# A change to a kernel

A Trainium2 kernel in Tile for eight cores. Each change is traced through the code before it is run; then its result is given, and at the end why.

## The inputs

From the reference program:

~~~python
kernel_name = 'mk_xattn_ffn_d2_seqx_r4_b75a77'
~~~

The reference program's inputs, by name, type and shape, before any split over the cores:

~~~text
x: bfloat16 [16, 256, 256]
ctx_1024: bfloat16 [16, 256, 256]
L0_ffn_gate_w: bfloat16 [256, 8]
L0_ffn_gate_b: bfloat16 [8]
L0_ffn_w1: bfloat16 [8, 256, 1024]
L0_ffn_b1: bfloat16 [8, 1024]
L0_ffn_w2: bfloat16 [8, 1024, 256]
L0_ffn_b2: bfloat16 [8, 256]
L1_xattn_w_q: bfloat16 [256, 256]
L1_xattn_w_kv: bfloat16 [512, 256]
L1_xattn_w_out: bfloat16 [256, 256]
L1_xattn_b_out: bfloat16 [256]
L1_ffn_w1: bfloat16 [1024, 256]
L1_ffn_b1: bfloat16 [1024]
L1_ffn_w2: bfloat16 [256, 1024]
L1_ffn_b2: bfloat16 [256]
~~~

## The kernel

This version passes the check below.

~~~python
import ml_dtypes
import numpy as np
from concourse import mybir
F32 = mybir.dt.float32
BF16 = mybir.dt.bfloat16
U32 = mybir.dt.uint32
F16 = mybir.dt.float16
ACTF = mybir.ActivationFunctionType
OP = mybir.AluOpType
AX = mybir.AxisListType
H, DK, D, E, FF, HID = 16, 16, 256, 8, 1024, 1024
EPS = 1e-5
def input_shard_spec():
    every = ("core_a", "core_b", "hbm")
    return {"x": (every, None, None), "ctx_1024": (every, None, None)}
def kernel(tc, ins, outs):
    nc = tc.nc
    V, S, G, T = nc.vector, nc.scalar, nc.gpsimd, nc.tensor
    out = outs[0]
    from contextlib import ExitStack
    with ExitStack() as stack:
        cpool = stack.enter_context(tc.tile_pool(name="consts", bufs=1))
        wk = stack.enter_context(tc.tile_pool(name="work", bufs=2))
        ps = stack.enter_context(tc.psum_pool(name="psum", bufs=1))
        def const(shape, dt, name):
            return cpool.tile(shape, dt, name=name)
        xf = ins["x"][:, :, :].flatten_outer_dims()
        cf = ins["ctx_1024"][:, :, :].flatten_outer_dims()
        xsb = const([128, 4, D], BF16, "xsb")
        csb = const([128, 4, D], BF16, "csb")
        ctxT = const([128, 2, 512], BF16, "ctxT")
        wqT = const([128, 2, D], BF16, "wqT")
        wkvT = const([128, 2, 2 * D], BF16, "wkvT")
        woT = const([128, 2, D], BF16, "woT")
        w1fT = const([128, 2, HID], BF16, "w1fT")
        w2fT = const([128, 8, D], BF16, "w2fT")
        b1T = const([128, 1, 64], BF16, "b1T")
        par = (np.arange(128) // 16) % 2
        cst = np.concatenate([np.stack([1.0 - par, par], 1), np.tile(np.arange(8.0), (128, 1)),
                              np.full((128, 4), -0.5)], 1).astype(np.float32)
        cst_t = nc.inline_tensor(cst, name="c_misc")
        ident_t = nc.inline_tensor(np.eye(128).astype(ml_dtypes.bfloat16), name="c_ident")
        cm = const([128, 14], F32, "cm")
        pmask, iota8, mhalf = cm[:, 0:2], cm[:, 2:10], cm[:, 10:14]
        identb = const([128, 128], BF16, "identb")
        gw = const([128, 2, E], BF16, "gw")
        gb = const([128, E], BF16, "gb")
        b2e = const([E, D], BF16, "b2e")
        bo = const([128, D], BF16, "bo")
        b2f = const([128, D], BF16, "b2f")
        b1f = const([128, 8], BF16, "b1f")
        w1_sb = [const([128, 2, FF], BF16, f"w1_{e}") for e in range(E)]
        w2_sb = [const([128, 8, D], BF16, f"w2_{e}") for e in range(E)]
        v0 = const([128, 4, H, 17], BF16, "v0")
        v1 = const([128, 4, H, 17], BF16, "v1")
        zero = const([128, 512], BF16, "zero")
        def load_expert(e):
            nc.sync.dma_start(out=w1_sb[e][:], in_=ins["L0_ffn_w1"][e, :, :].rearrange("(c p) f -> p c f", p=128))
            nc.sync.dma_start(out=w2_sb[e][:], in_=ins["L0_ffn_w2"][e, :, :].rearrange("(c p) d -> p c d", p=128))
        def load_rows(q, dst, src, hb):
            q.dma_start(out=dst[:, 2 * hb:2 * hb + 2, :],
                        in_=src[hb * 256:(hb + 1) * 256, :].rearrange("(b p) d -> p b d", p=128))
        load_rows(nc.scalar, xsb, xf, 0)
        nc.sync.dma_start_transpose(out=ctxT[:], in_=cf)
        nc.scalar.dma_start(out=cm[:], in_=cst_t[:])
        nc.scalar.dma_start(out=identb[:], in_=ident_t[:])
        load_rows(nc.scalar, csb, cf, 0)
        load_rows(nc.scalar, xsb, xf, 1)
        load_rows(nc.scalar, csb, cf, 1)
        nc.sync.dma_start_transpose(out=wkvT[:], in_=ins["L1_xattn_w_kv"][:, :])
        nc.sync.dma_start_transpose(out=wqT[:], in_=ins["L1_xattn_w_q"][:, :])
        nc.scalar.dma_start(out=gw[:], in_=ins["L0_ffn_gate_w"][:, :].rearrange("(c p) e -> p c e", p=128))
        nc.scalar.dma_start(out=gb[:], in_=ins["L0_ffn_gate_b"][:].partition_broadcast(128))
        nc.sync.dma_start_transpose(out=b1T[:], in_=ins["L0_ffn_b1"][:, :].rearrange("e (c p) -> (e c) p", p=128))
        load_expert(0)
        load_expert(1)
        nc.sync.dma_start(out=b2e[:], in_=ins["L0_ffn_b2"][:, :])
        nc.sync.dma_start(out=bo[:], in_=ins["L1_xattn_b_out"][:].partition_broadcast(128))
        nc.sync.dma_start(out=b2f[:], in_=ins["L1_ffn_b2"][:].partition_broadcast(128))
        nc.sync.dma_start(out=b1f[:], in_=ins["L1_ffn_b1"][:].rearrange("(c p) -> p c", p=128))
        for e in range(2, E):
            load_expert(e)
        nc.sync.dma_start_transpose(out=woT[:], in_=ins["L1_xattn_w_out"][:, :])
        nc.sync.dma_start_transpose(out=w1fT[:], in_=ins["L1_ffn_w1"][:, :])
        nc.sync.dma_start_transpose(out=w2fT[:], in_=ins["L1_ffn_w2"][:, :])
        x1 = const([128, 4, D], F32, "x1")
        acc = const([128, 4, D], F32, "acc")
        x3 = x1
        send = const([128, 4, D], BF16, "send")
        k1T = const([128, 2, 512], BF16, "k1T")
        w2q = const([128, 8, D], BF16, "w2q")
        bqh = const([128, D], F16, "bqh")
        b1c = const([128, 64], F32, "b1c")
        b1fc = const([128, 8], F32, "b1fc")
        def mm(shape, dt=F32):
            return ps.tile(shape, dt, name="mm", tag="mm", bufs=2)
        def layernorm(src, nb, dst):
            st = wk.tile([128, nb, 6], F32, name="st", tag="st")
            mv = wk.tile([128, nb, 2], F32, name="mv", tag="mv")
            for i in range(nb):
                V.bn_stats(out=st[:, i, :], in_=src[:, i, :])
                V.bn_aggr(out=mv[:, i, :], in_=st[:, i, :])
            rs = wk.tile([128, nb], F32, name="rs", tag="rs")
            G.tensor_scalar(out=rs[:], in0=mv[:, :, 1], scalar1=EPS, scalar2=None, op0=OP.add)
            G.tensor_tensor(out=rs[:], in0=rs[:], in1=mhalf[:, :nb], op=OP.pow)
            for i in range(nb):
                V.tensor_scalar(out=dst[:, i, :], in0=src[:, i, :], scalar1=mv[:, i, 0:1], scalar2=rs[:, i:i + 1],
                                op0=OP.subtract, op1=OP.mult)
        def transposes(src, nb):
            t = mm([128, 1024], BF16)
            for c in range(2):
                for i in range(nb):
                    o = (c * nb + i) * 128
                    T.transpose(t[:, o:o + 128], src[:, i, c * 128:(c + 1) * 128], identb[:])
            return t[:, :2 * nb * 128].rearrange("p (c n) -> p c n", c=2)
        def masked(psrc, qm):
            for c in range(2):
                for k in range(2):
                    if c == 0:
                        V.tensor_scalar(out=qm[c][:, k, :], in0=psrc[:, c, :], scalar1=pmask[:, k:k + 1],
                                        scalar2=None, op0=OP.mult)
                    else:
                        S.activation(out=qm[c][:, k, :], in_=psrc[:, c, :], func=ACTF.Copy, scale=pmask[:, k:k + 1])
        def qtiles(nq):
            return [wk.tile([128, 2, nq], BF16, name=f"qm{c}", tag=f"qm{c}") for c in range(2)]
        def quant43(src, dst, n, nonneg):
            u = wk.tile([128, n], F32, name="fq_u", tag="fqu")
            s = wk.tile([128, n], F32, name="fq_s", tag="fqs")
            q = wk.tile([128, n], BF16, name="fq_q", tag="fqq")
            mag = src
            if not nonneg:
                V.scalar_tensor_tensor(out=u[:], in0=src, scalar=-1.0, in1=src, op0=OP.mult, op1=OP.max)
                mag = u[:]
            V.tensor_scalar(out=u[:], in0=mag, scalar1=2.0 ** -6, scalar2=2.0 ** 20, op0=OP.max, op1=OP.mult)
            V.tensor_tensor(out=s[:], in0=src, in1=u[:], op=OP.add)
            V.tensor_tensor(out=q[:], in0=s[:], in1=u[:], op=OP.subtract)
            V.tensor_scalar(out=dst, in0=q[:], scalar1=2.0 ** 120, scalar2=2.0 ** -120, op0=OP.mult, op1=OP.mult)
        def attention(qm, kT, vaug, b0, nb, avs):
            nq = nb * 128
            kc, vb = (b0 // 2) * 256, (b0 // 2) * 2
            units = [(c, rp, kb) for c in range(2) for rp in range(2) for kb in range(2)]
            exs = {}
            def qk(u):
                c, rp, kb = units[u]
                sc = ps.tile([128, 2, 512], F32, name="sc", tag="sc", bufs=2)
                for j in range(2):
                    r = (2 * rp + j) * 32
                    T.matmul(sc[:, j, :2 * nq], lhsT=kT[r:r + 32, c, kc + kb * 128:kc + kb * 128 + 128],
                             rhs=qm[c][r:r + 32, :, :], start=True, stop=True)
                ex = wk.tile([128, 2, 512], BF16, name="ex", tag="ex", bufs=3)
                S.activation(out=ex[:, :, :2 * nq], in_=sc[:, :, :2 * nq], func=ACTF.Exp, scale=0.25)
                exs[u] = ex
            def av(u):
                c, rp, kb = units[u]
                ex = exs.pop(u)
                if u == 0:
                    for i in range(nb):
                        avs.append(ps.tile([128, H * 17], F32, name=f"av{i}", tag="av", bufs=2))
                for j in range(2):
                    for par in range(2):
                        h = c * 8 + (2 * rp + j) * 2 + par
                        for i in range(nb):
                            T.matmul(avs[i][:, h * 17:(h + 1) * 17],
                                     lhsT=ex[:, j, par * nq + i * 128:par * nq + (i + 1) * 128],
                                     rhs=vaug[:, vb + kb, h, :], start=(u == 0 and j == 0 and par == 0),
                                     stop=(u == 7 and j == 1 and par == 1), skip_group_check=True)
            steps = [lambda: qk(0)]
            for u in range(8):
                if u < 7:
                    steps.append(lambda u=u: qk(u + 1))
                steps.append(lambda u=u: av(u))
            return steps
        def normalize(av, dst):
            a = av[:].rearrange("p (h d) -> p h d", d=17)
            rc = wk.tile([128, H, 1], F32, name="rc", tag="rc")
            V.reciprocal(out=rc[:], in_=a[:, :, 16:17])
            V.tensor_tensor(out=dst, in0=a[:, :, 0:16], in1=rc[:].to_broadcast([128, H, 16]), op=OP.mult)
        def attn0(g):
            b0, nb = 2 * g, 2
            xn = wk.tile([128, nb, D], BF16, name="xn", tag="xn")
            layernorm(xsb[:, b0:b0 + nb, :], nb, xn)
            qm = qtiles(nb * 128)
            avs = []
            def begin():
                masked(transposes(xn, nb), qm)
            def end():
                for i in range(nb):
                    nrm = wk.tile([128, H, 16], F32, name="nrm", tag="nrm")
                    normalize(avs[i], nrm[:])
                    V.tensor_tensor(out=x1[:, b0 + i, :], in0=nrm[:].rearrange("p h d -> p (h d)"),
                                    in1=xsb[:, b0 + i, :], op=OP.add)
            return [begin], attention(qm, ctxT, v0, b0, nb, avs), [end]
        def prep_kv():
            def kstep(oc):
                p = mm([128, 512])
                for c in range(2):
                    T.matmul(p[:], lhsT=wkvT[:, c, oc * 128:(oc + 1) * 128], rhs=ctxT[:, c, :],
                             start=(c == 0), stop=(c == 1))
                V.tensor_copy(out=k1T[:, oc, :], in_=p[:])
            def vstep(b):
                p = mm([128, D])
                for c in range(2):
                    T.matmul(p[:], lhsT=ctxT[:, c, b * 128:(b + 1) * 128], rhs=wkvT[:, c, D:],
                             start=(c == 0), stop=(c == 1))
                V.tensor_copy(out=v1[:, b, :, 0:16], in_=p[:].rearrange("p (h d) -> p h d", h=H))
            return [lambda: kstep(0), lambda: kstep(1)] + [lambda b=b: vstep(b) for b in range(4)]
        def prep_ffn():
            def small():
                V.tensor_copy(out=bqh[:], in_=b2f[:])
                V.tensor_copy(out=b1fc[:], in_=b1f[:])
            def wstep(k):
                quant43(w2fT[:, 2 * k:2 * k + 2, :].rearrange("p j n -> p (j n)"),
                        w2q[:, 2 * k:2 * k + 2, :].rearrange("p j n -> p (j n)"), 512, False)
            return [small] + [lambda k=k: wstep(k) for k in range(4)]
        def route(b0, nb):
            st = {}
            nq = nb * 128
            w = wk.tile([128, nb, E], F32, name="wr", tag="wr")
            xT = wk.tile([128, 2, nq], BF16, name="xT", tag="xT")
            def ln():
                xnf = wk.tile([128, nb, D], F32, name="xnf", tag="xnf", bufs=1)
                layernorm(x1[:, b0:b0 + nb, :], nb, xnf)
                st["hi"] = hi = wk.tile([128, nb, D], BF16, name="hi", tag="xn")
                st["lo"] = lo = wk.tile([128, nb, D], BF16, name="lo", tag="lo", bufs=1)
                V.tensor_copy(out=hi[:], in_=xnf[:])
                V.tensor_tensor(out=lo[:], in0=xnf[:], in1=hi[:], op=OP.subtract)
            def thi():
                V.tensor_copy(out=xT[:], in_=transposes(st["hi"], nb))
            def tlo():
                st["xTl"] = xTl = wk.tile([128, 2, nq], BF16, name="xTl", tag="xTl", bufs=1)
                V.tensor_copy(out=xTl[:], in_=transposes(st["lo"], nb))
            def logits():
                lgp = mm([128, nb, E])
                for i in range(nb):
                    k = 0
                    for src in (xT, st["xTl"]):
                        for c in range(2):
                            T.matmul(lgp[:, i, :], lhsT=src[:, c, i * 128:(i + 1) * 128], rhs=gw[:, c, :],
                                     start=(k == 0), stop=(k == 3))
                            k += 1
                lg = wk.tile([128, nb, E], F32, name="lg", tag="lg")
                V.tensor_tensor(out=lg[:], in0=lgp[:], in1=gb[:].unsqueeze(1).to_broadcast([128, nb, E]), op=OP.add)
                m1 = wk.tile([128, nb, 8], F32, name="m1", tag="m1")
                i1 = wk.tile([128, nb, 8], U32, name="i1", tag="i1")
                fi = wk.tile([128, nb, 2], F32, name="fi", tag="fi")
                oh = wk.tile([128, nb, E], F32, name="oh", tag="oh")
                for i in range(nb):
                    V.max(out=m1[:, i, :], in_=lg[:, i, :])
                    V.max_index(out=i1[:, i, :], in_max=m1[:, i, :], in_values=lg[:, i, :])
                V.tensor_copy(out=fi[:], in_=i1[:, :, 0:2])
                dd = wk.tile([128, nb], F32, name="dd", tag="dd")
                V.tensor_tensor(out=dd[:], in0=m1[:, :, 1], in1=m1[:, :, 0], op=OP.subtract)
                th = wk.tile([128, nb], F32, name="th", tag="th")
                S.activation(out=th[:], in_=dd[:], func=ACTF.Tanh, scale=0.5)
                w1c = wk.tile([128, nb], F32, name="w1c", tag="w1c")
                w2c = wk.tile([128, nb], F32, name="w2c", tag="w2c")
                V.tensor_scalar(out=w1c[:], in0=th[:], scalar1=-0.5, scalar2=0.5, op0=OP.mult, op1=OP.add)
                V.tensor_scalar(out=w2c[:], in0=th[:], scalar1=0.5, scalar2=0.5, op0=OP.mult, op1=OP.add)
                for i in range(nb):
                    V.tensor_scalar(out=oh[:, i, :], in0=iota8, scalar1=fi[:, i, 0:1], scalar2=w1c[:, i:i + 1],
                                    op0=OP.is_equal, op1=OP.mult)
                    V.tensor_scalar(out=w[:, i, :], in0=iota8, scalar1=fi[:, i, 1:2], scalar2=w2c[:, i:i + 1],
                                    op0=OP.is_equal, op1=OP.mult)
                V.tensor_tensor(out=w[:], in0=w[:], in1=oh[:], op=OP.add)
                st["wb"] = wb = wk.tile([128, nb, E], BF16, name="wb", tag="wb")
                V.tensor_copy(out=wb[:], in_=w[:])
            def bias():
                t = mm([128, 1024], BF16)
                for i in range(nb):
                    T.transpose(t[:E, i * 128:(i + 1) * 128], st["wb"][:, i, :], identb[:])
                st["wT"] = wT = wk.tile([E, nq], BF16, name="wT", tag="wT")
                V.tensor_copy(out=wT[:], in_=t[:E, :nq])
            def bias2():
                p = mm([128, nb, D])
                for i in range(nb):
                    T.matmul(p[:, i, :], lhsT=st["wT"][:, i * 128:(i + 1) * 128], rhs=b2e[:], start=True, stop=True)
                V.tensor_tensor(out=acc[:, b0:b0 + nb, :], in0=p[:], in1=x1[:, b0:b0 + nb, :], op=OP.add)
            return xT, w, [ln, thi, tlo, logits], [bias, bias2]
        def moe(b0, nb, xT, w):
            nq = nb * 128
            hs = {}
            def stage1(e, t):
                if t == 0:
                    hs[e] = wk.tile([128, 8, nq], BF16, name="hT", tag="hT")
                p = ps.tile([128, 4, nq], F32, name="hp", tag="sc", bufs=2)
                for j in range(4):
                    fc = t * 4 + j
                    for c in range(2):
                        T.matmul(p[:, j, :], lhsT=w1_sb[e][:, c, fc * 128:(fc + 1) * 128], rhs=xT[:, c, :],
                                 start=(c == 0), stop=(c == 1))
                for j in range(4):
                    fc = t * 4 + j
                    S.activation(out=hs[e][:, fc, :], in_=p[:, j, :], func=ACTF.Gelu,
                                 bias=b1c[:, e * 8 + fc:e * 8 + fc + 1])
            def stage2(e, i):
                p = mm([128, D])
                for fc in range(8):
                    T.matmul(p[:], lhsT=hs[e][:, fc, i * 128:(i + 1) * 128], rhs=w2_sb[e][:, fc, :],
                             start=(fc == 0), stop=(fc == 7))
                V.scalar_tensor_tensor(out=acc[:, b0 + i, :], in0=p[:], scalar=w[:, i, e:e + 1],
                                       in1=acc[:, b0 + i, :], op0=OP.mult, op1=OP.add)
            steps = []
            for e in range(E + 1):
                for t in range(2):
                    if e < E:
                        steps.append(lambda e=e, t=t: stage1(e, t))
                    if e and t < nb:
                        steps.append(lambda e=e, t=t: stage2(e - 1, t))
            return steps
        def attn1(b0, nb):
            nq = nb * 128
            qm = qtiles(nq)
            st = {}
            avs = []
            def ln():
                st["xn"] = xn = wk.tile([128, nb, D], BF16, name="xn2", tag="xn")
                layernorm(acc[:, b0:b0 + nb, :], nb, xn)
            def tr():
                st["xT"] = xT = wk.tile([128, 2, nq], BF16, name="x2T", tag="x2T", bufs=1)
                V.tensor_copy(out=xT[:], in_=transposes(st["xn"], nb))
            def q():
                p = mm([128, 2, nq])
                for oc in range(2):
                    for c in range(2):
                        T.matmul(p[:, oc, :], lhsT=wqT[:, c, oc * 128:(oc + 1) * 128], rhs=st["xT"][:, c, :],
                                 start=(c == 0), stop=(c == 1))
                masked(p[:], qm)
            def nrm():
                st["o"] = o = wk.tile([128, nb, D], BF16, name="o", tag="o")
                for i in range(nb):
                    normalize(avs[i], o[:, i, :].rearrange("p (h d) -> p h d", h=H))
            def otr():
                st["oT"] = oT = wk.tile([128, 2, nq], BF16, name="oT", tag="oT", bufs=1)
                V.tensor_copy(out=oT[:], in_=transposes(st["o"], nb))
            def oproj():
                pp = mm([128, nb, D])
                for i in range(nb):
                    for c in range(2):
                        T.matmul(pp[:, i, :], lhsT=st["oT"][:, c, i * 128:(i + 1) * 128], rhs=woT[:, c, :],
                                 start=(c == 0), stop=(c == 1))
                V.tensor_tensor(out=x3[:, b0:b0 + nb, :], in0=pp[:], in1=acc[:, b0:b0 + nb, :], op=OP.add)
            return [ln, tr, q], attention(qm, k1T, v1, b0, nb, avs), [nrm, otr, oproj]
        def ffn1(b0, nb, use_act):
            nq = nb * 128
            st = {}
            def ln():
                st["xn"] = xn = wk.tile([128, nb, D], BF16, name="xn3", tag="xn")
                layernorm(x3[:, b0:b0 + nb, :], nb, xn)
            def tr():
                st["xT"] = xT = wk.tile([128, 2, nq], BF16, name="x3T", tag="x3T", bufs=1)
                V.tensor_copy(out=xT[:], in_=transposes(st["xn"], nb))
            def up(t):
                if t == 0:
                    st["hq"] = wk.tile([128, 8, nq], BF16, name="hq", tag="hT")
                n = 512 // nq
                r = wk.tile([128, n, nq], F32, name="r", tag="r")
                p = mm([128, n, nq])
                for j in range(n):
                    fc = t * n + j
                    for c in range(2):
                        T.matmul(p[:, j, :], lhsT=w1fT[:, c, fc * 128:(fc + 1) * 128], rhs=st["xT"][:, c, :],
                                 start=(c == 0), stop=(c == 1))
                for j in range(n):
                    fc = t * n + j
                    if use_act and j % 4 < 3:
                        S.activation(out=r[:, j, :], in_=p[:, j, :], func=ACTF.Relu, bias=b1fc[:, fc:fc + 1])
                    else:
                        V.tensor_scalar(out=r[:, j, :], in0=p[:, j, :], scalar1=b1fc[:, fc:fc + 1],
                                        scalar2=0.0, op0=OP.add, op1=OP.max)
                quant43(r[:].rearrange("p j n -> p (j n)"),
                        st["hq"][:, t * n:(t + 1) * n, :].rearrange("p j n -> p (j n)"), 512, True)
            def down(i):
                p = mm([128, D])
                for fc in range(8):
                    T.matmul(p[:], lhsT=st["hq"][:, fc, i * 128:(i + 1) * 128], rhs=w2q[:, fc, :],
                             start=(fc == 0), stop=(fc == 7))
                y = wk.tile([128, D], F16, name="y", tag="y")
                V.tensor_tensor(out=y[:], in0=p[:], in1=bqh[:], op=OP.add)
                V.tensor_tensor(out=send[:, b0 + i, :], in0=y[:], in1=x3[:, b0 + i, :], op=OP.add)
            return [ln, tr], [lambda t=t: up(t) for t in range(nq // 64)], [lambda i=i: down(i) for i in range(nb)]
        def bias_out(b0, nb):
            for i in range(nb):
                G.tensor_tensor(out=acc[:, b0 + i, :], in0=acc[:, b0 + i, :], in1=bo[:], op=OP.add)
        def run(steps):
            for f in steps:
                f()
        def weave(main, fill, every=1, start=0):
            fill = list(fill)
            for k, f in enumerate(main):
                f()
                if k >= start and (k - start) % every == 0 and fill:
                    fill.pop(0)()
            run(fill)
        def start():
            V.memset(zero[:], 0.0)
            G.memset(v0[:, :, :, 16:17], 1.0)
            p = mm([128, 512])
            for _ in range(16):
                T.matmul(p[:], lhsT=zero[:, 0:128], rhs=zero[:], start=True, stop=True)
        def vcopy(g):
            c4 = csb[:, 2 * g:2 * g + 2, :].rearrange("p b (h d) -> p b h d", h=H)
            if g == 0:
                S.activation(out=v0[:, 0:2, :, 0:16], in_=c4, func=ACTF.Copy)
            else:
                G.tensor_copy(out=v0[:, 2:4, :, 0:16], in_=c4)
        with tc.manual_schedule(engines={mybir.EngineType.PE, mybir.EngineType.Activation, mybir.EngineType.DVE,
                                         mybir.EngineType.Pool}):
            start()
            a0b, a0m, a0e = attn0(0)
            vcopy(0)
            run(a0b)
            a1b, a1m, a1e = attn0(1)
            vcopy(1)
            G.memset(v1[:, :, :, 16:17], 1.0)
            weave(a0m, a1b + prep_kv(), every=2, start=3)
            V.tensor_copy(out=b1c[:], in_=b1T[:, 0, :])
            run(a0e)
            xT0, w0, r0a, r0b = route(0, 2)
            r0a[0]()
            weave(a1m, r0a[1:], every=2, start=6)
            run(a1e)
            xT1, w1_, r1a, r1b = route(2, 2)
            weave(moe(0, 2, xT0, w0), r0b + r1a + r1b + prep_ffn(), every=2, start=0)
            q0b, q0m, q0e = attn1(0, 2)
            f0a, f0u, f0d = ffn1(0, 2, False)
            q0b[0]()
            bias_out(0, 2)
            m1 = moe(2, 2, xT1, w1_)
            run(m1[:2])
            q0b[1]()
            run(m1[2:4])
            q0b[2]()
            run(m1[4:6])
            run(q0m)
            q0e[0]()
            run(m1[6:8])
            q0e[1]()
            run(m1[8:10])
            q0e[2]()
            f0a[0]()
            run(m1[10:13])
            f0a[1]()
            weave(m1[13:], f0u + f0d, every=3, start=1)
            t = [attn1(b, 1) for b in (2, 3)]
            f = [ffn1(b, 1, True) for b in (2, 3)]
            t[0][0][0]()
            t[1][0][0]()
            bias_out(2, 2)
            run(t[0][0][1:])
            run(t[1][0][1:])
            run(t[0][1])
            t[0][2][0]()
            m = t[1][1]
            run(m[:6])
            t[0][2][1]()
            run(m[6:8])
            t[0][2][2]()
            f[0][0][0]()
            run(m[8:])
            t[1][2][0]()
            f[0][0][1]()
            run(f[0][1][:1])
            t[1][2][1]()
            run(f[0][1][1:])
            t[1][2][2]()
            f[1][0][0]()
            run(f[0][2])
            f[1][0][1]()
            run(f[1][1])
            run(f[1][2])
        every = const([128, 8, 4 * D], BF16, "every")
        with tc.collective(replica_groups=[list(range(8))], shared_outs=[every[:]], sems=1) as cc:
            (recv,) = cc.sems
            cc.remote_dma_broadcast_einops(every[:], send[:].rearrange("p b d -> p (b d)"), remote_sem=recv,
                                           repeat="R p f -> S p R f")
            cc.wait_inc(recv, 16, acquire=[every[:]])
        of = out[:, :, :].flatten_outer_dims().rearrange("(r b p) d -> p r b d", p=128, b=4)
        ev = every[:].rearrange("p r (b d) -> p r b d", b=4)
        for r in range(8):
            (nc.sync if r % 2 else nc.scalar).dma_start(out=of[:, r], in_=ev[:, r])
~~~

## The check

Each version is built for the chip and then run in the instruction-level simulator with its race detector on. The run must end, and the outputs must be finite and agree with the reference within bounds. A version can fail by a data race, a semaphore race, a deadlock, NaN or inf, wrong values, a read of memory that it has not written, or a refusal by the build. The simulator fills memory that was never written with NaN and refuses most reads of bytes that still belong to an earlier tile. Tile gives a tile its slot at its first write; tiles of one tag take their slots in the order in which the code first writes them, while other ready work may be reordered; a deadlock over slots is found when the kernel is built.

## Change 1, to the kernel above

~~~diff
--- before.py
+++ after.py
@@ -164,17 +164,16 @@
                                      lhsT=ex[:, j, par * nq + i * 128:par * nq + (i + 1) * 128],
                                      rhs=vaug[:, vb + kb, h, :], start=(u == 0 and j == 0 and par == 0),
                                      stop=(u == 7 and j == 1 and par == 1), skip_group_check=True)
-            steps = [lambda: qk(0)]
-            for u in range(8):
-                if u < 7:
-                    steps.append(lambda u=u: qk(u + 1))
-                steps.append(lambda u=u: av(u))
-            return steps
-        def normalize(av, dst):
-            a = av[:].rearrange("p (h d) -> p h d", d=17)
-            rc = wk.tile([128, H, 1], F32, name="rc", tag="rc")
-            V.reciprocal(out=rc[:], in_=a[:, :, 16:17])
-            V.tensor_tensor(out=dst, in0=a[:, :, 0:16], in1=rc[:].to_broadcast([128, H, 16]), op=OP.mult)
+            return [(lambda u=u: qk(u), lambda u=u: av(u)) for u in range(8)]
+        def normalize(avs, dsts):
+            rcs = []
+            for av in avs:
+                a = av[:].rearrange("p (h d) -> p h d", d=17)
+                rcs.append(wk.tile([128, H, 1], F32, name="rc", tag="rc"))
+                V.reciprocal(out=rcs[-1][:], in_=a[:, :, 16:17])
+            for av, rc, dst in zip(avs, rcs, dsts):
+                a = av[:].rearrange("p (h d) -> p h d", d=17)
+                V.tensor_tensor(out=dst, in0=a[:, :, 0:16], in1=rc[:].to_broadcast([128, H, 16]), op=OP.mult)
         def attn0(g):
             b0, nb = 2 * g, 2
             xn = wk.tile([128, nb, D], BF16, name="xn", tag="xn")
@@ -184,10 +183,10 @@
             def begin():
                 masked(transposes(xn, nb), qm)
             def end():
-                for i in range(nb):
-                    nrm = wk.tile([128, H, 16], F32, name="nrm", tag="nrm")
-                    normalize(avs[i], nrm[:])
-                    V.tensor_tensor(out=x1[:, b0 + i, :], in0=nrm[:].rearrange("p h d -> p (h d)"),
+                nrm = [wk.tile([128, H, 16], F32, name="nrm", tag="nrm") for _ in range(nb)]
+                normalize(avs, [n[:] for n in nrm])
+                for i in range(nb):
+                    V.tensor_tensor(out=x1[:, b0 + i, :], in0=nrm[i][:].rearrange("p h d -> p (h d)"),
                                     in1=xsb[:, b0 + i, :], op=OP.add)
             return [begin], attention(qm, ctxT, v0, b0, nb, avs), [end]
         def prep_kv():
@@ -274,7 +273,7 @@
                 p = mm([128, nb, D])
                 for i in range(nb):
                     T.matmul(p[:, i, :], lhsT=st["wT"][:, i * 128:(i + 1) * 128], rhs=b2e[:], start=True, stop=True)
-                V.tensor_tensor(out=acc[:, b0:b0 + nb, :], in0=p[:], in1=x1[:, b0:b0 + nb, :], op=OP.add)
+                V.tensor_tensor(out=acc[:, b0:b0 + nb, :], in0=p[:], in1=acc[:, b0:b0 + nb, :], op=OP.add)
             return xT, w, [ln, thi, tlo, logits], [bias, bias2]
         def moe(b0, nb, xT, w):
             nq = nb * 128
@@ -298,14 +297,20 @@
                     T.matmul(p[:], lhsT=hs[e][:, fc, i * 128:(i + 1) * 128], rhs=w2_sb[e][:, fc, :],
                              start=(fc == 0), stop=(fc == 7))
                 V.scalar_tensor_tensor(out=acc[:, b0 + i, :], in0=p[:], scalar=w[:, i, e:e + 1],
-                                       in1=acc[:, b0 + i, :], op0=OP.mult, op1=OP.add)
+                                       in1=(acc if e else x1)[:, b0 + i, :], op0=OP.mult, op1=OP.add)
             steps = []
-            for e in range(E + 1):
+            for e in range(E):
                 for t in range(2):
-                    if e < E:
-                        steps.append(lambda e=e, t=t: stage1(e, t))
-                    if e and t < nb:
-                        steps.append(lambda e=e, t=t: stage2(e - 1, t))
+                    steps.append(lambda e=e, t=t: stage1(e, t))
+                    if e and (e < E - 1 or nb == 1):
+                        if t < nb:
+                            steps.append(lambda e=e, t=t: stage2(e - 1, t))
+                    elif e and t:
+                        steps.append(lambda e=e: stage2(e - 1, 0))
+            steps.append(lambda: stage2(E - 1, 0))
+            for e in (E - 2, E - 1):
+                for i in range(1, nb):
+                    steps.append(lambda e=e, i=i: stage2(e, i))
             return steps
         def attn1(b0, nb):
             nq = nb * 128
@@ -327,8 +332,7 @@
                 masked(p[:], qm)
             def nrm():
                 st["o"] = o = wk.tile([128, nb, D], BF16, name="o", tag="o")
-                for i in range(nb):
-                    normalize(avs[i], o[:, i, :].rearrange("p (h d) -> p h d", h=H))
+                normalize(avs, [o[:, i, :].rearrange("p (h d) -> p h d", h=H) for i in range(nb)])
             def otr():
                 st["oT"] = oT = wk.tile([128, 2, nq], BF16, name="oT", tag="oT", bufs=1)
                 V.tensor_copy(out=oT[:], in_=transposes(st["o"], nb))
@@ -351,7 +355,7 @@
                 V.tensor_copy(out=xT[:], in_=transposes(st["xn"], nb))
             def up(t):
                 if t == 0:
-                    st["hq"] = wk.tile([128, 8, nq], BF16, name="hq", tag="hT")
+                    st["hq"] = wk.tile([128, 8, nq], BF16, name="hq", tag="hq")
                 n = 512 // nq
                 r = wk.tile([128, n, nq], F32, name="r", tag="r")
                 p = mm([128, n, nq])
@@ -384,13 +388,20 @@
         def run(steps):
             for f in steps:
                 f()
-        def weave(main, fill, every=1, start=0):
-            fill = list(fill)
+        def place(main, at):
             for k, f in enumerate(main):
+                for h in at.pop(k, []):
+                    h()
                 f()
-                if k >= start and (k - start) % every == 0 and fill:
-                    fill.pop(0)()
-            run(fill)
+            for k in sorted(at):
+                run(at[k])
+        def pipe(units, ahead=2):
+            steps = [u[0] for u in units[:ahead]]
+            for k, u in enumerate(units):
+                if k + ahead < len(units):
+                    steps.append(units[k + ahead][0])
+                steps.append(u[1])
+            return steps
         def start():
             V.memset(zero[:], 0.0)
             G.memset(v0[:, :, :, 16:17], 1.0)
@@ -412,60 +423,41 @@
             a1b, a1m, a1e = attn0(1)
             vcopy(1)
             G.memset(v1[:, :, :, 16:17], 1.0)
-            weave(a0m, a1b + prep_kv(), every=2, start=3)
+            xT0, w0, r0a, r0b = route(0, 2)
+            kv = prep_kv()
+            place(pipe(a0m + a1m), {
+                8: a1b, 10: [kv[0]], 12: [kv[1]], 14: [kv[2]],
+                18: a0e + [kv[3]], 20: r0a[:1] + [kv[4]], 22: [kv[5]], 27: r0a[1:2], 29: r0a[2:3], 31: r0a[3:]})
             V.tensor_copy(out=b1c[:], in_=b1T[:, 0, :])
-            run(a0e)
-            xT0, w0, r0a, r0b = route(0, 2)
-            r0a[0]()
-            weave(a1m, r0a[1:], every=2, start=6)
             run(a1e)
             xT1, w1_, r1a, r1b = route(2, 2)
-            weave(moe(0, 2, xT0, w0), r0b + r1a + r1b + prep_ffn(), every=2, start=0)
+            pf = prep_ffn()
+            m0 = moe(0, 2, xT0, w0)
+            m1 = moe(2, 2, xT1, w1_)
+            place(m0, {3: r1a[:1], 5: r0b[:1], 7: r0b[1:], 8: r1a[1:2], 9: r1a[2:3], 11: r1a[3:4], 15: r1b[:1],
+                       13: pf[:1], 14: pf[1:2], 16: pf[2:3], 18: pf[3:4], 20: pf[4:5]})
             q0b, q0m, q0e = attn1(0, 2)
             f0a, f0u, f0d = ffn1(0, 2, False)
             q0b[0]()
             bias_out(0, 2)
-            m1 = moe(2, 2, xT1, w1_)
-            run(m1[:2])
-            q0b[1]()
-            run(m1[2:4])
-            q0b[2]()
-            run(m1[4:6])
-            run(q0m)
-            q0e[0]()
-            run(m1[6:8])
-            q0e[1]()
-            run(m1[8:10])
-            q0e[2]()
-            f0a[0]()
-            run(m1[10:13])
-            f0a[1]()
-            weave(m1[13:], f0u + f0d, every=3, start=1)
+            m1[0]()
+            r1b1 = r1b[1]
+            place(m1[1:], {5: q0b[1:2], 7: q0b[2:3], 9: pipe(q0m) + q0e[:1], 8: [r1b1], 11: q0e[1:2], 13: q0e[2:3] + f0a[:1],
+                           17: f0a[1:2], 19: f0u[:1], 21: f0u[1:2], 23: f0u[2:3], 25: f0u[3:4]})
             t = [attn1(b, 1) for b in (2, 3)]
             f = [ffn1(b, 1, True) for b in (2, 3)]
             t[0][0][0]()
             t[1][0][0]()
+            run(f0d)
             bias_out(2, 2)
             run(t[0][0][1:])
-            run(t[1][0][1:])
-            run(t[0][1])
-            t[0][2][0]()
-            m = t[1][1]
-            run(m[:6])
-            t[0][2][1]()
-            run(m[6:8])
-            t[0][2][2]()
-            f[0][0][0]()
-            run(m[8:])
-            t[1][2][0]()
-            f[0][0][1]()
-            run(f[0][1][:1])
-            t[1][2][1]()
-            run(f[0][1][1:])
-            t[1][2][2]()
-            f[1][0][0]()
+            place(pipe(t[0][1] + t[1][1]), {
+                6: t[1][0][1:2], 8: t[1][0][2:3], 18: t[0][2][:1], 21: t[0][2][1:2], 23: t[0][2][2:3] + f[0][0][:1],
+                29: f[0][0][1:2], 31: f[0][1][:1], 33: f[0][1][1:]})
+            run(t[1][2])
+            run(f[1][0][:1])
             run(f[0][2])
-            f[1][0][1]()
+            run(f[1][0][1:])
             run(f[1][1])
             run(f[1][2])
         every = const([128, 8, 4 * D], BF16, "every")
~~~

### Trace

1. Hunks in order.
 - `attention` returns eight `(qk, av)` pairs. `normalize` takes lists and does both reciprocals first (tag `rc`).
 - `attn0.end` holds two `nrm` tiles.
 - `bias2` adds onto `acc` instead of `x1`.
 - `stage2` for e=0 reads `x1`; the moe step list is reordered (tags `hT`, `mm`, `sc`).
 - `attn1.nrm` passes lists to `normalize`.
 - `hq` moves to its own tag.
 - `weave` becomes `place` and `pipe`.
 - The driver is rewritten with numeric positions.

2. `pipe`, run by hand for 16 units: steps 0 and 1 are qk0 and qk1. Then qk(k+2) is at 2+2k and av(k) at 3+2k, up to k=13 (28, 29). av14 is at 30 and av15 at 31, so there are 32 steps. Is `ex` with `bufs=3` enough? ex0, ex1 and ex2 are live at step 2. av0 at step 3 reads ex0, then qk3 at step 4 takes that slot. The exp of qk3 waits on av0, whose matmuls sit earlier in the PE queue. For `sc` with two slots, qk2 needs only exp0, issued at step 0. No cycle arises in the middle (qk9 at 16, av7 at 17) or at the end.

3. `av` has two slots, and attn0 uses two tiles per group. Group 1 first writes its pair in av8 at step 19, which needs group 0's normalize to have been issued. Group 0's last matmul is av7 at 17. `18: a0e + [kv[3]]` runs before step 18, since `place` runs `at.pop(k, [])` before `f()`. So a0e reads complete sums, and av8 follows it. For the tail, t[0] and t[1] take one tile each; `18: t[0][2][:1]` again follows av7 at 17.

4. Producers before those steps. `8: a1b` fills the second `qm` pair; group 1's first qk is at step 14. In the tail, `6: t[1][0][1:2]` and `8: t[1][0][2:3]` precede step 14 too. `x2T` has one buffer: t[0]'s is last read in its `q`, run before the `place` call, so t[1]'s write at 6 can proceed. `r0a[:1]` at 20 reads `x1[0:2]`, written by a0e at 18.

5. `normalize`: two `rc` tiles are live and `rc` has two slots; two `nrm` tiles and two slots. The next call's first write waits only on multiplies already issued on the same engine. Each multiply takes one PSUM input (`a[:, :, 0:16]`) and one SBUF input, which respects the limit the Trainium skill gives for VectorE: at most one tensor input from PSUM.

6. `bias2` reads `acc`: is it written first? Moe indices for nb=2: s1(0,0)=0, s1(0,1)=1, s1(1,0)=2, s2(0,0)=3, s1(1,1)=4, s2(0,1)=5, and e≥2 starts at 4e−2. s2(0,i) writes `acc` from `x1` through `(acc if e else x1)`. In m0, `7: r0b[1:]` runs after index 5, so both rows exist. In m1 the list is `m1[1:]`, so `8: [r1b1]` runs before m1[9], after m1[3] and m1[5]. The bias is neither overwritten nor read from unwritten bytes.

7. `x3 = x1` is an alias. Could oproj overwrite x1 before the e=0 read? Rows 0:2 are written by `q0e[2:3]` at key 13 of m1, long after m0. Rows 2:4 are written by t's oproj, after all of m1. Both reads come first.

8. Moe ending: e=6 is at 22 to 25 (s2(5,0) at 23, s2(5,1) at 25). Then s1(7,0)=26, s1(7,1)=27, s2(6,0)=28, s2(7,0)=29, s2(6,1)=30, s2(7,1)=31. All sixteen (e,i) pairs appear once. `hT` with two slots: hs[7] at 26 takes hs[5]'s slot, last read at 25. hs[6] lives until 30 in the other. m1[0] takes hs[6]'s slot after m0 has ended. No slot is wanted from a later reader.

9. `hq` has three tiles in two slots: f0, f[0], f[1]. f[1]'s write needs f0's readers, `run(f0d)`, issued before the tail pipe. Space: the constants sum to 124952 bytes per partition, `every` (16384) included. The work tags come to about 59440 with the new 8192. The total of about 184392 stands against about 208 KiB, so the growth fits.

10. Tag `xn` (two slots), in write order: attn0(0), attn0(1), hi0, hi1, q0, f0, t0, t1, f[0], f[1].
 - hi0 (key 20) follows a0b; hi1 (m0 key 3) follows a1b.
 - q0 follows `r0a[1:2]` at 27; f0 (m1 key 13) follows `r1a[1:2]` at m0 key 8.
 - t0 follows q0's `tr` at key 5; t1 follows `f0a[1:2]` at 17.
 - f[0] at 23 follows t0's `tr`; f[1] follows t1's at 6.
 `lo`, `xnf` and `xTl`, one buffer each, are also released before route 1 writes them (m0 keys 3 and 9 against 29 and 31). Every one closes.

11. Routing order: logits at 31 give `wb` for `5: r0b[:1]`. For route 1, r1a runs at m0 keys 3, 8, 9 and 11, and r1b[0] at 15. xT1 exists before m1[0]. `wT` has one tile per route in two slots. `mm` tiles are evacuated in the step that fills them, so a third one waits only on earlier reads. Among what the evacuations wait on are earlier PE work, the Tanh of `logits` on ScalarE, and Pool's layernorm power and `bias_out`; these last three wait on earlier VectorE work.

12. Remaining order: `bias_out(0, 2)` follows q0's layernorm; `bias_out(2, 2)` follows both t layernorms and precedes t's oproj. `w2q` is finished at m0 key 20, and `f0d` runs after `f0u` at 19 to 25. Waiting for `w2fT` on VectorE cannot cycle, because those sync DMAs load into their own constants. Keys beyond the list (`33: f[0][1][1:]`) are run by the closing `for k in sorted(at)`. f[1]'s `tr` follows both f[0] ups, freeing the single `x3T`. All four send blocks get their `down`.

13. PSUM: `mm` 2 banks, `sc` 2×2 and `av` 2 make 8, as before. PE interleaves the attention groups only across separate `av` banks, so the single `start` per tile clears no other open group's bits.

14. No fault was found. The riskiest new access is `bias2` reading `acc`, closed by keys 7 and 8 falling after s2(0,1). Next is the reuse of `av`, closed by a0e at 18 before step 19. The change only reorders fp32 additions, so the values should stay within bounds. The forecast is a pass.

Verdict before the run: it passes the check (chance of passing: 90 in 100).

### Result

The version passed the check.

## Why change 1 passed

A near version deadlocked:

~~~text
concourse.bass_interp.DeadlockException: Deadlock detected!
Tile hT_1616 (needed by I-1626, InstActivation from kernel.py::292) is waiting for a slot of tag 'hT' (without tag= or offset=, a tile's tag is its name) of pool 'work' (bufs=2); all of that tag's slots are held by hT_1539, hq_1485.
If the tiles on a line above must be live at the same time, raise bufs= for their tag or give some of them another tag.
Core 0, ins I-1627, InstActivation from kernel.py::292 deadlocked waiting for instruction I-1626, InstActivation from kernel.py::292 to start in instruction I-1627
[cut]
~~~

From that version to this one:

~~~diff
--- before.py
+++ after.py
@@ -356,5 +356,5 @@
             def up(t):
                 if t == 0:
-                    st["hq"] = wk.tile([128, 8, nq], BF16, name="hq", tag="hT")
+                    st["hq"] = wk.tile([128, 8, nq], BF16, name="hq", tag="hq")
                 n = 512 // nq
                 r = wk.tile([128, n, nq], F32, name="r", tag="r")
~~~

The version passes because `hq` has its own tag: `name="hq", tag="hq"`. The new `moe` list is where it could most easily have broken. For nb=2 its tail is stage1(7,0) at 26, stage1(7,1) at 27, stage2(6,0) at 28, stage2(7,0) at 29, stage2(6,1) at 30, stage2(7,1) at 31. So hs[6] is still to be read when hs[7] is consumed, and both `hT` slots are needed at once.

The near version kept `tag="hT"`. `19: f0u[:1]` first writes `hq` before m1[20], ahead of hs[6] at m1[22], and `hq` stays live until `run(f0d)` after m1. At m1[26] the slots hold hs[6] and `hq`. That matches the message: a Gelu activation waits for an `hT` slot "held by hT_1539, hq_1485". `hT_1616` is likely m1's hs[7]; the message does not give the expert.

The PE queue closes the cycle: stage2(7,0) waits for hs[7], and stage2(6,1), which would free hs[6], stands behind it. The rule, tiles of one tag sharing `bufs` slots, comes from the message.

In the kernel before the change the shared tag was safe because stage2(6,1) at 29 preceded stage2(7,0) at 30.

On a chip. No chip run of this version is shown, and a pass in the simulator leaves that open.

The trace in hindsight. The forecast was right. Steps 8 and 9 decided it: step 8 counts hs[6] live until 30 and gives its slots in `hT` without `hq`, and step 9 gives `hq` its own slots. The trace did not ask what the shared tag would do, and step 14 names `bias2` and `av` as the riskiest accesses, not this one.

Step 11, "`mm` tiles are evacuated in the step that fills them", is false for `start()`: its `p` is never read, and its slot is freed once its 16 matmuls are done. Nothing turns on it.

The recounted 124952 and 59440 bytes, the `pipe` positions and the moe indices are correct. The pass settles the doubts about slots, when the kernel is built, and about the fp32 reordering, in the simulator.

To carry over. When a step list is reordered so that one tile's last read moves behind the next tile's first read on the same engine, count every live tile of that tag, including a differently named one that shares it, against `bufs`.
